# A change to a kernel

A Trainium2 kernel in raw Bass. Each change is traced through the code before it is run; then its result is given, and at the end why.

## The inputs

The reference program's inputs, by name, type and shape:

~~~text
L0_attn_inputs: float32 [1, 2048, 128]
L0_attn_Wq: float32 [128, 128]
L0_attn_bq: float32 [128]
L0_attn_Wk: float32 [128, 128]
L0_attn_bk: float32 [128]
L0_attn_Wv: float32 [128, 128]
L0_attn_bv: float32 [128]
L0_attn_Wo: float32 [128, 128]
L0_attn_bo: float32 [128]
L0_ffn_in_proj_w: float32 [384, 128]
L0_ffn_in_proj_b: float32 [384]
L0_ffn_out_proj_w: float32 [128, 128]
L0_ffn_out_proj_b: float32 [128]
L0_ffn_gate_w: float32 [8, 128]
L0_ffn_gate_b: float32 [8]
L0_ffn_expert_w: float32 [8, 128, 128]
L0_ffn_expert_b: float32 [8, 128]
L0_ffn_ln1_w: float32 [128]
L0_ffn_ln1_b: float32 [128]
L0_ffn_ln2_w: float32 [128]
L0_ffn_ln2_b: float32 [128]
L1_attn_norm_w: float32 [128]
L1_attn_in_proj_w: float32 [772, 128]
L1_attn_conv_w: float32 [512, 4]
L1_attn_conv_b: float32 [512]
L1_attn_dt_bias: float32 [4]
L1_attn_A_log: float32 [4]
L1_attn_D: float32 [4]
L1_attn_ssm_norm_w: float32 [256]
L1_attn_out_proj_w: float32 [128, 256]
L1_attn_post_norm_w: float32 [128]
L1_attn_gate_w: float32 [344, 128]
L1_attn_up_w: float32 [344, 128]
L1_attn_down_w: float32 [128, 344]
L1_ffn_gate_w: float32 [16, 128]
L1_ffn_expert_bias: float32 [16]
L1_ffn_w_gate: float32 [16, 128, 128]
L1_ffn_w_up: float32 [16, 128, 128]
L1_ffn_w_down: float32 [16, 128, 128]
L1_ffn_shared_gate_w: float32 [128, 128]
L1_ffn_shared_up_w: float32 [128, 128]
L1_ffn_shared_down_w: float32 [128, 128]
~~~

## The kernel

This version passes the check below. Parts that the changes do not touch are left out, as marked.

~~~python
from contextlib import ExitStack
import numpy as np
import concourse.bass as bass
from concourse import mybir
F32 = mybir.dt.float32
BF16 = mybir.dt.bfloat16
F32R = mybir.dt.float32r
I32 = mybir.dt.int32
ALU = mybir.AluOpType
ACT = mybir.ActivationFunctionType
AX_X = mybir.AxisListType.X
P = 128
S = 2048
E = 128
# ... lines 15 to 21 left out
NEG = -1.0e30
# ... lines 23 to 29 left out
DI = 2 * E
NS = 128
MH = 4
HD = DI // MH
CONV = 4
# ... lines 35 to 40 left out
for _name, _n in (("wq", E), ("wk", E), ("wv", E), ("wo", E),
                  ("fq", E), ("fk", E), ("fv", E), ("fo", E), ("fg", NE), ("fe", NE * E),
                  ("mxbc", DI + 2 * NS), ("mzdt", DI + MH), ("mo", 2 * E), ("mg", INTER), ("mu", INTER),
# ... lines 44 to 61 left out
for _name, _n in (("bv", E), ("bo", E), ("fbv", E), ("fbo", E), ("ln1w", E), ("ln1b", E), ("ln2w", E),
                  ("ln2b", E), ("fgb", NE), ("dtb", MH), ("alog", MH), ("dskip", MH), ("ebias", RE)):
# ... lines 64 to 68 left out
for _name, _n in (("ident", P), ("upto", P), ("after", P), ("ones", P),
# ... lines 70 to 83 left out
    def sb(self, ctx, name, shape, dt=F32, side=None):
        return ctx.enter_context(self.nc.sbuf_tensor(name, shape, dt, side=side))
# ... lines 86 to 93 left out
    def r(self, name):
        a, b = R_COLS[name]
        return self.R[:, a:b]
    def k(self, name):
        a, b = K_COLS[name]
        return self.K[:, a:b]
# ... lines 100 to 103 left out
def load_stage(g, aps):
# ... lines 105 to 108 left out
    with nc.Block() as block:
# ... lines 110 to 122 left out
        def _(act):
# ... lines 124 to 127 left out
            nc.scalar.copy(g.ident_r[:], g.k("ident")).then_inc(const_ready, 1)
            fill_spread(g, g.q_spread, Q_PARTS, const_ready)
def fill_spread(g, spread, which, done):
    heads = g.k("ident").rearrange("p (h d) -> p h d", d=D)
# ... lines 132 to 134 left out
def front_stage(g, pre, wq, wk, bq, bk, first, rope, tail=None, eps=1e-5):
    nc = g.nc
    with ExitStack() as ctx:
# ... lines 138 to 153 left out
        ps = ctx.enter_context(nc.psum_tensor(pre + "front_ps", [P, 8, 512], F32))
        S_ = lambda name: g.sem(pre + name)
        sel_clear, sel_in, v_ones = S_("k_spread_clear"), S_("k_spread_in"), S_("v_ones")
        xt_ps, xt_sb, xrt_ps, xrt_sb = S_("xt_ps"), S_("xt_sb"), S_("xrt_ps"), S_("xrt_sb")
        qk_ps, high_in, cut_done, low_in = S_("qk_ps"), S_("qk_high"), S_("qk_cut"), S_("qk_low")
        if rope:
            trig, cs_done, sw_left, sw_right, roped = S_("rope_tables"), S_("rope_cos"), S_("rope_left"), S_("rope_right"), S_("roped")
# ... lines 161 to 177 left out
        with nc.Block() as block:
# ... lines 179 to 206 left out
            def _(pe):
# ... lines 208 to 220 left out
                def turn_x(b):
# ... lines 222 to 224 left out
                    for i in range(4):
                        mm = pe.transpose(bank[:, P * i:P * i + P], g.X[:, 4 * b + i, :], g.k("ident"))
                    mm.then_inc(xt_ps, 1)
                def turn_r(b):
                    bank = open_slot(("r", b))
                    pe.wait_ge(roped, b + 1)
                    for i in range(4):
                        mm = pe.transpose(bank[:, P * i:P * i + P], XR[:, 4 * b + i, :], g.k("ident"))
# ... lines 233 to 241 left out
                def heads(b):
                    if b:
                        pe.wait_ge(a_done, b)
                    for i in range(4):
                        t = 4 * b + i
                        for n in range(NG):
                            mm = pe.transpose(ps[:, i, P * n:P * n + P], g.OT[:, n, P * t:P * t + P], g.k("ident"))
                    mm.then_inc(o_ps, 1)
                def turn_a(b):
# ... lines 251 to 253 left out
                    for i in range(4):
                        mm = pe.transpose(ps[:, 4, P * i:P * i + P], A[:, b % 2, i, :], g.k("ident"))
# ... lines 256 to 404 left out
class AttentionPlan:
    EARLY, AHEAD, FIRST_AHEAD, CUT_AFTER = 2, 4, 1, 8
    def __init__(self, causal):
# ... lines 408 to 415 left out
        self.before = stream[:cuts[0]]
        self.halves = [[] for _ in range(2 * len(self.steps))]
        for u in range(last):
            part, n_halves, x = stream[cuts[u]:cuts[u + 1]], 2 * self.key_tiles(u), 0
            n_max = sum(one[0] == "max" for one in part)
            for one in part:
                at = min(n_halves - 1, x * n_halves // max(1, n_max))
                self.halves[2 * self.first[u] + at].append(one)
# ... lines 424 to 470 left out
    def after(self, stream, one):
        at, n = stream.index(one) + 1, 0
        ahead = self.AHEAD if one[1] else self.FIRST_AHEAD
        while n < ahead and at < len(stream):
            n += stream[at][0] == "max"
            at += 1
        return at
# ... lines 478 to 487 left out
def attention_stage(g, pre, causal, wq, wv, bq, bv):
# ... lines 489 to 492 left out
    with ExitStack() as ctx:
# ... lines 494 to 510 left out
        ring_ps, ring_read = g.sem(pre + "ring_filled"), g.sem(pre + "ring_read")
# ... lines 512 to 534 left out
        with nc.Block() as block:
            @block.gpsimd
            def _(pool):
                pool.memset(shift[:].bitcast(F32), 0.0).then_inc(cleared, 1)
                bias = g.r(bv).rearrange("p (h d) -> p h d", d=D).unsqueeze(1).to_broadcast([P, 4, H, D])
                for b in range(NB):
                    pool.wait_ge(ring_read, plan.query_at[("value", b)] + 1)
# ... lines 542 to 549 left out
                for u in range(1, len(units)):
                    if u % NG == 2 and u + 2 < len(units):
                        late_rest(units[u + 2][0])
                    pool.wait_ge(ring_read, plan.query_at[("turn", u)] + 1)
# ... lines 554 to 559 left out
            def _(pe):
                def maximum(one):
# ... lines 562 to 566 left out
                    diag = causal and b == P * (qt + 1)
                    if q == 0 and c == 0:
                        pe.wait_ge(ring_read, plan.query_at[("query", u, jp)] + 1)
                    if q == 0 and u < NG:
                        pe.wait_ge(ring_read, plan.query_at[("spread", 2 * n + jp, c)] + 1)
                    if k >= 2:
                        pe.wait_ge(max_read, k - 1)
                    for x in range(2):
                        rows = slice(64 * x, 64 * x + 64)
                        mm = pe.matmul(ps1[:, k % 2, x, 0:b - a], q_open[rows, u % 2, jp, P * q:P * q + P],
                                       g.KA[rows, 2 * n + jp, a:b], start=True, stop=not diag)
                    if diag:
# ... lines 579 to 584 left out
                def query(one):
# ... lines 586 to 588 left out
                    if r >= RING:
                        pe.wait_ge(ring_read, r - RING + 1)
# ... lines 591 to 597 left out
                def turn(one):
                    u = one[1]
                    r = plan.query_at[one]
                    if r >= RING:
                        pe.wait_ge(ring_read, r - RING + 1)
# ... lines 603 to 609 left out
                def ring_slot(one):
                    r = plan.query_at[one]
                    if r >= RING:
                        pe.wait_ge(ring_read, r - RING + 1)
# ... lines 614 to 644 left out
                def scores(st, j):
# ... lines 646 to 648 left out
                    lo, diag = low(u, s), causal and s >= 4 * i
# ... lines 650 to 652 left out
                    if freed(r):
                        pe.wait_ge(ring_read, freed(r))
                    rows = slice(64 * x, 64 * x + 64)
                    mm = pe.matmul(bank(r)[:, lo:512], g.KA[rows, 2 * n + jp, P * s:P * s + P],
                                   q_shift[rows, u % 2, jp, lo:512], start=True, stop=not diag)
                    if diag:
# ... lines 659 to 662 left out
                def sums(st):
# ... lines 664 to 670 left out
                    pe.wait_ge(ring_read, plan.exp_at[("exp", st, HG - 1)] + 1)
# ... lines 672 to 696 left out
            def _(act):
# ... lines 698 to 701 left out
                for r, one in enumerate(plan.act_work):
                    act.wait_ge(ring_ps, r + 1)
                    if one[0] == "spread":
                        _, n, b = one
                        nc.scalar.activation(g.KA[:, n, 512 * b:512 * b + 512], ps2[:, r % RING, :], ACT.Identity,
                                             bias=g.c("shift_rows", n % 2)).then_inc(ring_read, 1)
                        continue
                    if one[0] == "value":
                        nc.scalar.copy(head_values(one[1]),
                                       ps2[:, r % RING, :].rearrange("p (t h d) -> p t h d", t=4, d=D)).then_inc(ring_read, 1)
                        continue
                    if one[0] == "late":
# ... lines 714 to 718 left out
                        act.nop().then_inc(ring_read, 1)
                        continue
                    if one[0] == "query":
# ... lines 722 to 724 left out
                        nc.scalar.copy(q_open[:, u % 2, jp, :], ps2[:, r % RING, :]).then_inc(ring_read, 1)
                        continue
                    if one[0] == "turn":
# ... lines 728 to 730 left out
                        nc.scalar.copy(shift_row[:, u % 2, :], ps2[:, r % RING, :]).then_inc(ring_read, 1)
# ... lines 732 to 737 left out
                    nc.scalar.activation(probs[:, st % 2, j, lo:512], bank(r)[:, lo:512],
                                         ACT.Exp, scale=SCALE).then_inc(ring_read, 1)
# ... lines 740 to 743 left out
            def _(dve):
                dve.wait_ge(cleared, 1)
                for one in plan.dve_work:
# ... lines 747 to 760 left out
                    if one[0] == "shift":
                        dve.wait_ge(ring_read, plan.query_at[("turn", 0)] + 1)
# ... lines 763 to 783 left out
class Count:
    def __init__(self, sem):
        self.sem, self.n = sem, 0
    def up(self, ins):
        ins.then_inc(self.sem, 1)
        self.n += 1
        return self.n
def token_stats(dve, src, st, mv, var, eps, stepped, var_done):
    for i in range(4):
        at = stepped.up(dve.bn_stats(st[:, i, :], src[:, i, :]))
    dve.wait_ge(stepped.sem, at)
    for i in range(4):
        at = stepped.up(dve.bn_aggr(mv[:, i, :], st[:, i, :]))
    dve.wait_ge(stepped.sem, at)
# ... lines 798 to 801 left out
def apply_norm(nc, dst, src, rstd, nb, done):
    for i in range(4):
        nc.scalar.activation(dst[:, i, :], src[:, i, :], ACT.Identity, scale=rstd[:, i:i + 1],
                             bias=nb[:, i:i + 1]).then_inc(done, 1)
class StepSizes:
    def __init__(self, g, ctx, pre, half):
        self.g, self.tok = g, slice(8 * half, 8 * half + 8)
        self.first = 8 * half
        self.small = g.sb(ctx, pre + "small", [P, 6, 8, MH])
# ... lines 811 to 813 left out
    def logits(self, pe, bank):
        g = self.g
        for t in range(8):
            at = CONV - 1 + P * (self.first + t)
            mm = pe.matmul(bank[:, MH * t:MH * t + MH], g.UT[:, at:at + P], g.w("mzdt")[:, DI:DI + MH], start=True, stop=True)
        return mm
    def sums(self, pe, bank):
        g = self.g
        pe.wait_ge(self.a_done, 1)
        for n, name in enumerate(("upto", "after", "ones")):
            mm = pe.matmul(bank[:, 8 * MH * n:8 * MH * (n + 1)], g.k(name),
                           g.a[:, self.tok, :].rearrange("p c h -> p (c h)"), start=True, stop=True)
        return mm
    def then(self, dve, ins):
        dve.wait_ge(self.steps.sem, self.steps.up(ins))
    def raw(self, dve, src):
        g, small, dt = self.g, self.small, self.g.dt[:, self.tok, :]
        self.then(dve, dve.tensor_tensor(dt, src.rearrange("p (c h) -> p c h", h=MH), over_tiles(g.r("dtb"), 8), ALU.add))
# ... lines 832 to 858 left out
    def decays(self, act, src, done):
        dst = self.g.decay[:, :, self.tok, :].rearrange("p n c h -> p n (c h)")
        act.activation(dst, src.rearrange("p (n k) -> p n k", n=3), ACT.Exp).then_inc(done, 1)
def attention_tail_stage(g, pre, wo, bo, eps=1e-5):
    nc = g.nc
    DVE_E, ACT_E = 4, NE - 4
    with ExitStack() as ctx:
# ... lines 866 to 873 left out
        ps = ctx.enter_context(nc.psum_tensor(pre + "tail_ps", [P, 8, 512], F32))
# ... lines 875 to 905 left out
        ms_step, u_scaled, u_mean, u_done, ut_ps, ut_sb, ut_clear = (g.sem("u_" + x) for x in (
            "step", "scale", "mean", "tokens", "turned", "copied", "cleared"))
# ... lines 908 to 911 left out
        with nc.Block() as block:
# ... lines 913 to 917 left out
            def _(pe):
                def heads(b):
                    if b:
                        pe.wait_ge(a_done, b)
                    for i in range(4):
                        t = 4 * b + i
                        for n in range(NG):
                            mm = pe.transpose(ps[:, i, P * n:P * n + P], g.OT[:, n, P * t:P * t + P], g.k("ident"))
                    mm.then_inc(o_ps, 1)
                def turn(b):
# ... lines 928 to 930 left out
                    for i in range(4):
                        mm = pe.transpose(ps[:, 4, P * i:P * i + P], A[:, b % 2, i, :], g.k("ident"))
# ... lines 933 to 947 left out
                def turn_x1(b):
# ... lines 949 to 951 left out
                    for i in range(4):
                        mm = pe.transpose(ps[:, 6, P * i:P * i + P], g.X1[:, 4 * b + i, :], g.k("ident"))
# ... lines 954 to 963 left out
                def turn_comb(b):
# ... lines 965 to 969 left out
                    for i in range(4):
                        mm = pe.transpose(ps[0:NE, 6, P * i:P * i + P], comb[:, 4 * b + i, :], g.k("ident"))
# ... lines 972 to 995 left out
                def add_scaled(t):
                    i = t % 4
                    pe.wait_ge(e_scaled, ACT_E * (t + 1))
                    for e in range(ACT_E):
                        mm = pe.matmul(ps[:, 7, P * i:P * i + P], g.k("ident"), scaled[:, t % 2, e, :],
# ... lines 1001 to 1011 left out
                def turn_u(b):
# ... lines 1013 to 1017 left out
                    for i in range(4):
                        mm = pe.transpose(ps[:, 6, P * i:P * i + P], U[:, b % 2, i, :], g.k("ident"))
# ... lines 1020 to 1034 left out
                sizes.sums(pe, ps[:, 3, 8 * MH:]).then_inc(sums_ps, 1)
# ... lines 1036 to 1076 left out
            def _(act):
# ... lines 1078 to 1094 left out
                def scale(t):
# ... lines 1096 to 1100 left out
                    for e in range(ACT_E):
                        nc.scalar.activation(scaled[:, t % 2, e, :], ps[:, 2 * (t % 3) + 1, P * e:P * e + P], ACT.Copy,
                                             scale=comb[:, t, DVE_E + e:DVE_E + e + 1]).then_inc(e_scaled, 1)
# ... lines 1104 to 1114 left out
                def copy_ut(b):
                    act.wait_ge(ut_ps, b + 1)
                    at = CONV - 1 + 512 * b
                    nc.scalar.activation(g.UT[:, at:at + 512], ps[:, 6, :], ACT.Identity, scale=g.c("mnorm")).then_inc(ut_sb, 1)
# ... lines 1119 to 1128 left out
                for b in range(NB):
                    for i in range(4):
                        if b == 0 and i == 0:
                            copy_ct(0)
                        scale(4 * b + i)
# ... lines 1134 to 1152 left out
                sizes.decays(nc.scalar, ps[:, 3, 8 * MH:32 * MH], decays)
# ... lines 1154 to 1157 left out
            def _(dve):
# ... lines 1159 to 1186 left out
                def then(ins):
                    dve.wait_ge(gate_step, gating.up(ins))
# ... lines 1189 to 1260 left out
                sizes.raw(dve, ps[:, 3, 0:8 * MH])
# ... lines 1262 to 1270 left out
class MixerChain:
    ROWS = [min(P, INTER - P * n) for n in range(3)]
    def __init__(self, g, ctx, m):
        self.g, self.m = g, m
        sb = lambda name, shape: g.sb(ctx, "t3_" + name, shape)
# ... lines 1276 to 1279 left out
        self.junk = sb("squares", [P, 2, DI])
# ... lines 1281 to 1287 left out
        S_ = lambda x: g.sem("t3_" + x)
        self.squares, self.sums_in, self.rms_done = S_("squares"), S_("mean_squares"), S_("rms")
        self.turned, self.xs_sb, self.o_ps, self.y_done, self.xy_done = (
            S_("xs_turned"), S_("xs_copied"), S_("out_ps"), S_("y"), S_("x_plus_y"))
        self.squares2, self.sums2, self.rms2 = S_("squares2"), S_("mean_squares2"), S_("rms2")
        self.scaled, self.n_ps, self.n_sb = S_("scaled"), S_("n_turned"), S_("n_copied")
        self.gate_ps, self.up_ps, self.acted3, self.hid3_done, self.down3 = (
            S_("gate3"), S_("up3"), S_("silu3"), S_("hid3"), S_("down3"))
        self.stepped, self.sum_done, self.var1, self.rstd1, self.nb1, self.applied = (
            S_(x) for x in ("step", "sum", "var", "rstd", "mean", "applied"))
        self.stats = Count(self.stepped)
    def power(self, pool, dst, src, due, b, done):
        pool.wait_ge(due, b + 1)
        pool.tensor_tensor(dst, src, self.g.half[:, 0:4], ALU.pow).then_inc(done, 1)
# ... lines 1302 to 1308 left out
    def turn_xs(self, pe, b, A, B):
        for n, bank in enumerate((A, B)):
            for i in range(4):
                mm = pe.transpose(bank[:, P * i:P * i + P], self.m.xs[:, 4 * b + i, P * n:P * n + P], self.g.k("ident"))
# ... lines 1313 to 1320 left out
    def turn_n(self, pe, b, B):
        pe.wait_ge(self.scaled, b + 1)
        for i in range(4):
            mm = pe.transpose(B[:, P * i:P * i + P], self.normed[:, i, :], self.g.k("ident"))
# ... lines 1325 to 1342 left out
        mm.then_inc(self.down3, 1)
    def square(self, act, b):
        for i in range(4):
            if 4 * b + i >= 2:
                act.wait_ge(self.squares, 4 * b + i - 1)
            act.activation(self.junk[:, i % 2, :], self.m.xs[:, 4 * b + i, :], ACT.Square,
                           accum_out=self.ss[:, 0, b, i:i + 1]).then_inc(self.squares, 1)
    def copy_xs(self, act, b, A, B):
        for n in range(2):
            act.wait_ge(self.turned, 2 * b + n + 1)
            if b and n == 0:
                act.wait_ge(self.o_ps, b)
            act.activation(self.xsT[:, n, :], (A, B)[n], ACT.Identity, scale=self.g.c("mssm", n)).then_inc(self.xs_sb, 1)
    def square2(self, act, b):
        act.wait_ge(self.y_done, 4 * b + 4)
        if b == 0:
            act.wait_ge(self.squares, 4)
        for i in range(4):
            if 4 * b + i >= 2:
                act.wait_ge(self.squares2, 4 * b + i - 1)
            act.activation(self.junk[:, i % 2, 0:E], self.g.Y[:, 4 * b + i, :], ACT.Square,
                           accum_out=self.ss[:, 1, b, i:i + 1]).then_inc(self.squares2, 1)
    def copy_n(self, act, b, B):
        act.wait_ge(self.n_ps, b + 1)
        act.activation(self.NT[:], B, ACT.Identity, scale=self.g.c("mpost")).then_inc(self.n_sb, 1)
    def silu3(self, act, b, n, A):
        r = self.ROWS[n]
        act.wait_ge(self.gate_ps, 3 * b + n + 1)
        if b and n == 0:
            act.wait_ge(self.down3, b)
        act.activation(self.hid3[0:r, n, :], A[0:r, :], ACT.Silu).then_inc(self.acted3, 1)
    def apply(self, nc, b):
        nc.scalar.wait_ge(self.nb1, b + 1)
        apply_norm(nc, self.g.X[:, 4 * b:4 * b + 4, :], self.g.Y[:, 4 * b:4 * b + 4, :], self.rstd[:, 0, b, :],
                   self.nb[:, 0, b, :], self.applied)
    def mean_squares(self, dve, b, eps):
        dve.wait_ge(self.squares, 4 * b + 4)
        dve.tensor_scalar(self.ss[:, 0, b, :], self.ss[:, 0, b, :], 1.0 / DI, eps, ALU.mult, ALU.add).then_inc(self.sums_in, 1)
    def residual(self, dve, b, A):
        dve.wait_ge(self.o_ps, b + 1)
        dve.wait_ge(self.rms_done, b + 1)
        for i in range(4):
            dve.scalar_tensor_tensor(out=self.g.Y[:, 4 * b + i, :], in0=A[:, P * i:P * i + P],
                                     scalar=self.rms[:, 0, b, i:i + 1], in1=self.g.X[:, 4 * b + i, :],
                                     op0=ALU.mult, op1=ALU.add).then_inc(self.y_done, 1)
    def mean_squares2(self, dve, b, eps):
        dve.wait_ge(self.squares2, 4 * b + 4)
        dve.tensor_scalar(self.ss[:, 1, b, :], self.ss[:, 1, b, :], 1.0 / E, eps, ALU.mult, ALU.add).then_inc(self.sums2, 1)
    def scale(self, dve, b):
        dve.wait_ge(self.rms2, b + 1)
        dve.wait_ge(self.y_done, 4 * b + 4)
        if b:
            dve.wait_ge(self.n_ps, b)
        dve.tensor_tensor(self.normed[:], self.g.Y[:, 4 * b:4 * b + 4, :], over_cols(self.rms[:, 1, b, :], E),
                          ALU.mult).then_inc(self.scaled, 1)
    def gated(self, dve, b, n, B):
        r, k = self.ROWS[n], 3 * b + n
        dve.wait_ge(self.up_ps, k + 1)
        dve.wait_ge(self.acted3, k + 1)
        dve.tensor_tensor(self.hid3[0:r, n, :], self.hid3[0:r, n, :], B[0:r, :], ALU.mult).then_inc(self.hid3_done, 1)
    def add_mlp(self, dve, b, A, eps):
        y = self.g.Y[:, 4 * b:4 * b + 4, :]
        dve.wait_ge(self.down3, b + 1)
        dve.wait_ge(self.xy_done, b + 1)
        dve.tensor_tensor(y, y, A.rearrange("p (q e) -> p q e", e=E), ALU.add).then_inc(self.sum_done, 1)
        dve.wait_ge(self.sum_done, b + 1)
        token_stats(dve, y, self.st[:, 0, b], self.mv[:, 0, b], self.var[:, 0, b, :], eps, self.stats, self.var1)
    def mean(self, dve, b):
        dve.wait_ge(self.rstd1, b + 1)
        minus_mean(dve, self.mv[:, 0, b], self.rstd[:, 0, b, :], self.nb[:, 0, b, :], self.nb1)
def state_space_stage(g, m, t, eps=1e-5, eps_rms=1e-6):
    nc = g.nc
    C = NT
    ITEMS, COPY_B, COPY_C, X0, X1, T_X0, Z0, T_X1, Z1, T_B = 9, 0, 1, 2, 3, 4, 5, 6, 7, 8
    with ExitStack() as ctx:
        sb = lambda name, shape: g.sb(ctx, "mx_" + name, shape)
        taps = sb("taps", [P, CONV, DI])
        pad = sb("pad", [P, 2, CONV - 1 + S])
        xbc = sb("xbc", [P, 2, 4, 512])
        z = sb("z", [P, 2, 4, DI])
# ... lines 1423 to 1429 stand in the diff
        sums_sb = sb("decay_sums", [P, 24 * MH])
        al = sb("al", [P, 4, MH, P])
        seg = sb("seg", [P, 8, MH, P])
        gm = sb("gm", [P, 2, P])
        states = sb("states", [P, 4, DI])
        carry = sb("carry", [P, DI])
        ps = ctx.enter_context(nc.psum_tensor("mx_ps", [P, 8, 512], F32))
        S_ = lambda name: g.sem("mx_" + name)
        rows_in, taps_in, pad_clear = S_("rows_in"), S_("taps"), S_("pad_cleared")
        sums_in, decays = S_("sums_copied"), S_("decays")
        ring_ps, ring_read = S_("ring_filled"), S_("ring_read")
        silu_x, conv_step, conv_done, silu_bc = S_("silu_x"), S_("conv_step"), S_("conv"), S_("silu_bc")
        xd_done, xs_done, al_done = S_("xd"), S_("xs"), S_("al")
# ... lines 1443 to 1448 stand in the diff
        y_bank = lambda c: ps[:, 6 + c % 2, :]
        U0 = CONV - 1
        cols = lambda n: slice(512 * n, 512 * n + 512)
        heads2 = lambda v, x: v[:, :, P * x:P * x + P].rearrange("p t (h w) -> p t h w", h=2)
        with nc.Block() as block:
            @block.sync
            def _(sp):
                sp.dma_start(rows, g.aps["conv_rows"].rearrange("(k c) -> k c", k=CONV).partition_broadcast(P))\
                    .then_inc(rows_in, 16)
                sp.dma_start(g.XA[:, :, 0:X_FIRST, :], experts_of(g)[:, :, 0:X_FIRST, :]).then_inc(g.experts_in, 16)
                sp.dma_start(g.XA[:, :, X_FIRST, :], experts_of(g)[:, :, RE, :]).then_inc(g.experts_in, 16)
            @block.gpsimd
            def _(pool):
                pool.memset(pad[:, :, 0:U0], 0.0).then_inc(pad_clear, 1)
                pool.wait_ge(rows_in, 16)
                pool.tensor_tensor(taps[:], rows, g.w("mxbc")[:, 0:DI].unsqueeze(1).to_broadcast([P, CONV, DI]),
                                   ALU.mult).then_inc(taps_in, 1)
                t.pool_chain(pool, 0)
            @block.tensor
            def _(pe):
                def slot(n, item):
                    k = ITEMS * n + item
                    if k >= 2:
                        pe.wait_ge(ring_read, k - 1)
                    return ring(k)
                def project(n, item):
                    at = 2 + item
                    pe.matmul(slot(n, item), g.w("mxbc")[:, P * at:P * at + P], g.UT[:, U0 + 512 * n:U0 + 512 * n + 512],
                              start=True, stop=True).then_inc(ring_ps, 1)
                def convolve(n, x):
                    bank = slot(n, X0 + x)
                    if n == 0 and x == 0:
                        pe.wait_ge(taps_in, 1)
                    for k in range(CONV):
                        mm = pe.matmul(bank, taps[:, k, P * x:P * x + P], g.UT[:, 512 * n + k:512 * n + k + 512],
                                       start=(k == 0), stop=(k == CONV - 1))
                    mm.then_inc(ring_ps, 1)
                def gate(n, half):
                    bank = slot(n, (Z0, Z1)[half])
                    for i in range(2):
                        t = U0 + P * (4 * n + 2 * half + i)
                        mm = pe.matmul(bank[:, DI * i:DI * i + DI], g.UT[:, t:t + P], g.w("mzdt")[:, 0:DI],
                                       start=True, stop=True)
                    mm.then_inc(ring_ps, 1)
                def turn_x(n, x):
                    bank = slot(n, (T_X0, T_X1)[x])
                    pe.wait_ge(silu_x, 2 * n + x + 1)
                    for i in range(4):
                        mm = pe.transpose(bank[:, P * i:P * i + P], xbc[:, n % 2, x, P * i:P * i + P], g.k("ident"))
                    mm.then_inc(ring_ps, 1)
                def turn_b(n):
                    bank = slot(n, T_B)
                    pe.wait_ge(silu_bc, 2 * n + 1)
                    for i in range(4):
                        mm = pe.transpose(bank[:, P * i:P * i + P], xbc[:, n % 2, 2, P * i:P * i + P], g.k("ident"))
                    mm.then_inc(ring_ps, 1)
                def decays_of(c):
                    pe.wait_ge(al_done, MH * (c + 1))
                    if c == 12:
                        pe.wait_ge(t.y_done, 4)
                    if c == 13:
                        pe.wait_ge(t.n_sb, 1)
                    if c >= 2:
                        pe.wait_ge(exp_done, c - 1)
                    pe.matmul(d_bank(c), g.k("after"), al[:, c % 4].rearrange("p h i -> p (h i)"),
                              start=True, stop=True).then_inc(d_ps, 1)
                def scores(c):
                    n, i = c // 4, c % 4
                    tok = slice(P * i, P * i + P)
                    pe.wait_ge(silu_bc, 2 * n + 2)
                    if c >= 2:
                        pe.wait_ge(state_done, c - 1)
                    if c == 1:
                        sizes.logits(pe, s_bank(c)[:, P + DI:])
                    if c == 5:
                        sizes.sums(pe, s_bank(c)[:, P + DI + 8 * MH:])
                    mm = pe.matmul(s_bank(c)[:, 0:P], xbc[:, n % 2, 2, tok], xbc[:, n % 2, 3, tok], start=True, stop=True)
                    if c + 1 < C:
                        pe.wait_ge(ring_read, ITEMS * n + T_B + 1)
                        pe.wait_ge(xs_done, n + 1)
                        mm = pe.matmul(s_bank(c)[:, P:P + DI], btok[:, n % 2, i, :], xs[:, n % 2, i, :],
                                       start=True, stop=True)
                    mm.then_inc(sc_ps, 1)
                def outputs(c):
# ... lines 1533 to 1540 stand in the diff
                        pe.matmul(y_bank(c)[:, HD * h:HD * h + HD], seg[:, c % 8, h, :],
                                  xd[:, n % 2, i, HD * h:HD * h + HD], start=False, stop=(h == MH - 1))
                    if c:
                        pe.wait_ge(state_done, c)
                    else:
                        pe.wait_ge(cleared, 1)
                    pe.matmul(y_bank(c)[:, DI:2 * DI], xbc[:, n % 2, 3, P * i:P * i + P], states[:, c % 4, :],
                              start=True, stop=True).then_inc(y_ps, 1)
                project(0, COPY_B)
                project(0, COPY_C)
                decays_of(0)
                convolve(0, 0)
                convolve(0, 1)
                turn_x(0, 0)
                gate(0, 0)
                turn_x(0, 1)
                gate(0, 1)
                turn_b(0)
                for c in range(1, 4):
                    decays_of(c)
                scores(0)
                for b in range(NB):
                    n = b + 1
                    for i in range(4):
                        c = 4 * b + i
                        if n < NB and i == 0:
                            project(n, COPY_B)
                            project(n, COPY_C)
                        if c == 8:
                            pe.wait_ge(exp_done, 12)
                            pe.wait_ge(y_out, 4)
                            t.turn_xs(pe, 0, d_bank(0), d_bank(1))
                        if c == 9:
                            t.project(pe, 0, d_bank(0))
                        if n < NB and i == 1:
                            convolve(n, 0)
                        if n < NB and i == 2:
                            convolve(n, 1)
                            turn_x(n, 0)
                        if n < NB and i == 3:
                            gate(n, 0)
                            turn_x(n, 1)
                            gate(n, 1)
                            turn_b(n)
                        if c == 11:
                            t.turn_n(pe, 0, d_bank(1))
                        if i < 3:
                            scores(c + 1)
                        if c == 12:
                            pe.wait_ge(ring_read, ITEMS * NB)
                        if 12 <= c < 15:
                            t.gate_up(pe, 0, c - 12, ring(0), ring(1))
                        outputs(c)
                        if n < NB and i == 3:
                            for k in range(4):
                                decays_of(4 * n + k)
                            scores(4 * n)
                t.project_down(pe, 0, ring(0))
            @block.scalar
            def _(act):
                def copy_pad(n, x):
                    act.wait_ge(ring_ps, ITEMS * n + x + 1)
                    nc.scalar.copy(pad[:, x, U0 + 512 * n:U0 + 512 * n + 512], ring(ITEMS * n + x)).then_inc(ring_read, 1)
# ... lines 1604 to 1626 stand in the diff
                    if n >= 2:
                        act.wait_ge(y_out, 4 * (n - 2) + 4)
                    nc.scalar.activation(z[:, n % 2, 2 * half:2 * half + 2, :].rearrange("p t c -> p (t c)"), ring(k),
                                         ACT.Silu).then_inc(ring_read, 1)
                def copy_b(n):
                    k = ITEMS * n + T_B
                    act.wait_ge(ring_ps, k + 1)
                    if n >= 2:
                        act.wait_ge(sc_ps, 4 * (n - 2) + 4)
                    nc.scalar.copy(btok[:, n % 2].rearrange("p t c -> p (t c)"), ring(k)).then_inc(ring_read, 1)
                def spread_a(c):
                    if c >= 4:
                        act.wait_ge(d_ps, c - 3)
                    if c >= 8:
                        act.wait_ge(sizes.a_done, 1)
                    for h in range(MH):
                        nc.scalar.activation(al[:, c % 4, h, :], g.k("upto"), ACT.Copy,
                                             scale=a[:, c, h:h + 1]).then_inc(al_done, 1)
                def exponent(c):
                    act.wait_ge(d_ps, c + 1)
                    if c >= 8:
                        act.wait_ge(y_ps, c - 7)
                    nc.scalar.activation(seg[:, c % 8].rearrange("p h i -> p (h i)"), d_bank(c), ACT.Exp).then_inc(exp_done, 1)
                spread_a(0)
                act.wait_ge(pad_clear, 1)
                copy_pad(0, 0)
                copy_pad(0, 1)
                exponent(0)
                spread_a(1)
                spread_a(2)
                silu_conv(0, 0)
# ... lines 1658 to 1666 stand in the diff
                for c in range(1, 4):
                    exponent(c)
                for b in range(NB - 1):
                    n = b + 1
                    copy_pad(n, 0)
                    copy_pad(n, 1)
                    if n == 3:
                        act.wait_ge(y_out, 4)
                        t.square(nc.scalar, 0)
                        t.copy_xs(nc.scalar, 0, d_bank(0), d_bank(1))
                    for c in range(4 * n, 4 * n + 4):
                        spread_a(c)
                        if c == 14:
                            t.square2(nc.scalar, 0)
                    if b == 0:
                        sizes.exp_raw(nc.scalar)
                        sizes.log(nc.scalar)
                    if b == 1:
                        act.wait_ge(sums_in, 1)
                        sizes.decays(nc.scalar, sums_sb[:], decays)
                    silu_conv(n, 0)
# ... lines 1688 to 1696 stand in the diff
                        t.copy_n(nc.scalar, 0, d_bank(1))
                    for c in range(4 * n, 4 * n + 4):
                        exponent(c)
                for n in range(3):
                    t.silu3(nc.scalar, 0, n, ring(0))
                t.apply(nc, 0)
            @block.vector
            def _(dve):
                conv = Count(conv_step)
                def convolve(n, x):
                    out = xbc[:, n % 2, 2 + x, :]
                    tap = lambda k: pad[:, x, 512 * n + k:512 * n + k + 512]
                    dve.wait_ge(ring_read, ITEMS * n + x + 1)
                    if n >= 2:
                        dve.wait_ge(sc_ps, 4 * (n - 2) + 4)
                        dve.wait_ge(y_ps, 4 * (n - 2) + 4)
                    at = conv.up(dve.tensor_scalar(out, tap(CONV - 1), g.c("mconv", CONV * (2 + x) + CONV - 1),
                                                   g.c("mconvb", 2 + x), ALU.mult, ALU.add))
                    for k in range(CONV - 1):
                        dve.wait_ge(conv_step, at)
                        ins = dve.scalar_tensor_tensor(out=out, in0=tap(k), scalar=g.c("mconv", CONV * (2 + x) + k),
                                                       in1=out, op0=ALU.mult, op1=ALU.add)
                        if k < CONV - 2:
                            at = conv.up(ins)
                    ins.then_inc(conv_done, 1)
                def values(n, x):
                    k = ITEMS * n + (T_X0, T_X1)[x]
                    dve.wait_ge(ring_ps, k + 1)
                    if n >= 2:
                        dve.wait_ge(y_ps, 4 * (n - 2) + 4)
                    scale = dt[:, 4 * n:4 * n + 4, 2 * x:2 * x + 2].unsqueeze(3).to_broadcast([P, 4, 2, HD])
                    dve.tensor_tensor(heads2(xd[:, n % 2], x), ring(k).rearrange("p (t h w) -> p t h w", t=4, h=2), scale,
                                      ALU.mult).then_inc(xd_done, 1)
                def decayed(n):
                    dve.wait_ge(xd_done, 2 * n + 2)
                    if n:
                        dve.wait_ge(sc_ps, 4 * (n - 2) + 4 if n >= 2 else 1)
                    if n == 2:
                        dve.wait_ge(decays, 1)
                    scale = decay[:, 1, 4 * n:4 * n + 4, :].rearrange("p t h -> p (t h)")
                    dve.tensor_tensor(xs[:, n % 2].rearrange("p t (h w) -> p (t h) w", h=MH),
                                      xd[:, n % 2].rearrange("p t (h w) -> p (t h) w", h=MH), over_cols(scale, HD),
                                      ALU.mult).then_inc(xs_done, 1)
                def weigh(c):
                    dve.wait_ge(sc_ps, c + 1)
                    if c >= 2:
                        dve.wait_ge(w_done, c - 1)
                    dve.tensor_tensor(gm[:, c % 2], s_bank(c)[:, 0:P], g.k("upto"), ALU.mult).then_inc(gm_done, 1)
                    dve.wait_ge(gm_done, c + 1)
                    dve.wait_ge(exp_done, c + 1)
                    dve.tensor_tensor(seg[:, c % 8], seg[:, c % 8], gm[:, c % 2].unsqueeze(1).to_broadcast([P, MH, P]),
                                      ALU.mult).then_inc(w_done, 1)
                def carry_on(c):
                    if c == 0:
                        dve.wait_ge(cleared, 1)
                    else:
                        dve.wait_ge(state_done, c)
                    head = lambda v: v.rearrange("p (h w) -> p h w", h=MH)
                    dve.tensor_tensor(head(carry[:]), head(states[:, c % 4, :]), over_cols(decay[:, 2, c, :], HD),
                                      ALU.mult).then_inc(carried, 1)
                    dve.wait_ge(carried, c + 1)
                    if c >= 3:
                        dve.wait_ge(y_ps, c - 2)
                    dve.tensor_tensor(states[:, (c + 1) % 4, :], carry[:], s_bank(c)[:, P:P + DI], ALU.add)\
                       .then_inc(state_done, 1)
                def finish(c):
                    n, i = c // 4, c % 4
                    dve.wait_ge(y_ps, c + 1)
                    y = m.xs[:, c, :]
                    dve.tensor_tensor(y.rearrange("p (h w) -> p h w", h=MH),
                                      y_bank(c)[:, DI:2 * DI].rearrange("p (h w) -> p h w", h=MH),
                                      over_cols(decay[:, 0, c, :], HD), ALU.mult).then_inc(y_scaled, 1)
                    dve.wait_ge(y_scaled, c + 1)
                    dve.tensor_tensor(y, y, y_bank(c)[:, 0:DI], ALU.add).then_inc(y_sum, 1)
                    dve.wait_ge(y_sum, c + 1)
                    if i % 2 == 0:
                        dve.wait_ge(ring_read, ITEMS * n + (Z0, Z1)[i // 2] + 1)
                    dve.tensor_tensor(y, y, z[:, n % 2, i, :], ALU.mult).then_inc(y_out, 1)
                dve.memset(states[:, 0, :], 0.0).then_inc(cleared, 1)
                convolve(0, 0)
# ... lines 1777 to 1780 left out
                for b in range(NB):
                    n = b + 1
                    for i in range(4):
# ... lines 1784 to 1787 left out
                        if c == 1:
                            sizes.raw(dve, s_bank(c)[:, P + DI:P + DI + 8 * MH])
                        if c == 5:
                            dve.tensor_copy(sums_sb[:], s_bank(c)[:, P + DI + 8 * MH:]).then_inc(sums_in, 1)
# ... lines 1792 to 1803 left out
                        if c == 11:
                            t.scale(dve, 0)
                        if c >= 13:
                            t.gated(dve, 0, c - 13, ring(1))
# ... lines 1808 to 1815 left out
                t.add_mlp(dve, 0, ring(0), eps)
                t.mean(dve, 0)
def mixer_tail_stage(g, m, t, out, eps=1e-5, eps_rms=1e-6):
# ... lines 1819 to 1826 left out
    with ExitStack() as ctx:
# ... lines 1828 to 1841 left out
        ps = ctx.enter_context(nc.psum_tensor("t3_ps", [P, 8, 512], F32))
        A, B = ps[:, 6, :], ps[:, 7, :]
        S_ = lambda x: g.sem("t3_" + x)
        x_ps, x_sb, logits, sig = S_("x_turned"), S_("x_copied"), S_("logits"), S_("sigmoid")
        routed, choice, c_turned, c_sb = (S_(x) for x in ("route_step", "choice", "c_turned", "c_copied"))
        c_out, c_in = S_("c_stored"), [S_("c_spread%d" % n) for n in range(4)]
        gu_ps, acted, used, h_done, down = (S_(x) for x in ("gate_up", "silu", "used", "hid", "down"))
        out_sb, back, fin, var2, rstd2, nb2, sent = (S_(x) for x in ("out_copied", "back", "fin", "fvar", "frstd", "fmean", "final"))
        stored, xb_in = S_("stored"), S_("later_experts_in")
        blk = lambda t, b: t[:, 4 * b:4 * b + 4, :]
        four = lambda v: v.rearrange("p (q e) -> p q e", e=E)
        with nc.Block() as block:
# ... lines 1854 to 1888 left out
            def _(pe):
# ... lines 1890 to 1899 left out
                def turn_x(b):
                    pe.wait_ge(applied, 4 * b + 4)
                    for i in range(4):
                        mm = pe.transpose(B[:, P * i:P * i + P], g.X[:, 4 * b + i, :], g.k("ident"))
# ... lines 1904 to 1910 left out
                def turn_c(b):
                    pe.wait_ge(choice, b + 1)
                    for i in range(4):
                        mm = pe.transpose(B[0:RE, P * i:P * i + P], score[:, i, :], g.k("ident"))
                    mm.then_inc(c_turned, 1)
                def turn_back(b):
# ... lines 1917 to 1922 left out
                    for i in range(4):
                        mm = pe.transpose(A[:, P * i:P * i + P], outT[:, P * i:P * i + P], g.k("ident"))
# ... lines 1925 to 2032 left out
            def _(dve):
                stats = t.stats
                routing = Count(routed)
                def choose(b):
                    def then(ins):
                        dve.wait_ge(routed, routing.up(ins))
                    dve.wait_ge(sig, b + 1)
                    then(dve.tensor_tensor(ranked[:], score[:], over_tiles(g.r("ebias"), 4), ALU.add))
                    for i in range(4):
                        at = routing.up(dve.max(top[:, i, :], ranked[:, i, :]))
                    dve.wait_ge(routed, at)
                    for i in range(4):
                        at = routing.up(dve.match_replace(left[:, i, :], top[:, i, :], ranked[:, i, :], NEG))
                    dve.wait_ge(routed, at)
# ... lines 2047 to 2085 left out
                for b in range(NB):
                    c = b + 1
                    for x in range(NX):
# ... lines 2089 to 2101 left out
                        if x == 5:
                            t.scale(dve, c)
# ... lines 2104 to 2117 left out
def layers(nc, aps, out):
    with ExitStack() as ctx:
# ... lines 2120 to 2143 left out
        with ExitStack() as octx:
# ... lines 2145 to 2149 left out
            g.dt = g.sb(ctx, "dt", [P, NT, MH])
            g.a = g.sb(ctx, "a", [P, NT, MH])
            g.decay = g.sb(ctx, "decay", [P, 3, NT, MH])
            g.Aneg = g.sb(ctx, "Aneg", [P, MH])
# ... lines 2154 to 2158 left out
        with ExitStack() as mctx:
            m = Mamba()
            m.xs = g.sb(mctx, "m_xs", [P, NT, DI])
# ... lines 2162 to 2167 left out
def host_layout(inputs):
# ... lines 2169 to 2174 left out
    parts = {
# ... lines 2176 to 2178 left out
        "mxbc": mw[DI:2 * DI + 2 * NS].T, "mzdt": np.concatenate([mw[0:DI], mw[2 * DI + 2 * NS:]]).T,
# ... lines 2180 to 2192 left out
    rows = {
# ... lines 2194 to 2196 left out
        "alog": f[m + "A_log"], "dskip": f[m + "D"], "ebias": f[r + "expert_bias"],
# ... lines 2198 to 2204 left out
    consts = {
        "ident": np.eye(P), "mask_qk": np.where(i[None, :] > i[:, None], NEG, 0.0),
# ... lines 2207 to 2210 left out
    for name in ("ident", "mask_qk", "mask_kq"):
# ... lines 2212 to 2220 left out
    return {
# ... lines 2222 to 2226 left out
        "conv_rows": c32(f[m + "conv_w"][0:DI].T.reshape(-1)),
# ... lines 2228 to 2241 left out
~~~

## The check

Each version is built for the chip and then run in the instruction-level simulator with its race detector on. The run must end, and the outputs must be finite and agree with the reference within bounds. A version can fail by a data race, a semaphore race, a deadlock, NaN or inf, wrong values, a read of memory that it has not written, or a refusal by the build. The simulator fills memory that was never written with NaN and refuses most reads of bytes that still belong to an earlier tile.

## Change 1, to the kernel above

~~~diff
--- before.py
+++ after.py
@@ -1423,7 +1423,7 @@
         rows = z[:, 0]
         xd = sb("xd", [P, 2, 4, DI])
         xs = sb("xs", [P, 2, 4, DI])
-        skip = sb("skip", [P, 2, 4, DI])
+        diag = sb("skip_diag", [P, 2, P])
         btok = sb("btok", [P, 2, 4, NS])
         dt, a, decay = g.dt, g.a, g.decay
         sizes = StepSizes(g, ctx, "mx_", 1)
@@ -1443,6 +1443,7 @@
         d_ps, exp_done, sc_ps, gm_done, w_done = S_("d_ps"), S_("exp"), S_("scores_ps"), S_("gm"), S_("weights")
         cleared, carried, state_done = S_("state_cleared"), S_("carried"), S_("state")
         y_ps, y_scaled, y_sum, y_out = S_("y_ps"), S_("y_scaled"), S_("y_sum"), S_("y_out")
+        diag_in = S_("skip_diag_in")
         ring = lambda k: ps[:, k % 2, :]
         d_bank = lambda c: ps[:, 2 + c % 2, :]
         s_bank = lambda c: ps[:, 4 + c % 2, :]
@@ -1533,8 +1534,11 @@
                     n, i = c // 4, c % 4
                     if c >= 2:
                         pe.wait_ge(y_out, c - 1)
-                    pe.wait_ge(ring_read, ITEMS * n + T_X1 + 1)
-                    pe.matmul(y_bank(c)[:, 0:DI], g.k("ident"), skip[:, n % 2, i, :], start=True, stop=False)
+                    if c == 0:
+                        pe.wait_ge(diag_in, MH)
+                    for x in range(2):
+                        pe.matmul(y_bank(c)[:, P * x:P * x + P], xbc[:, n % 2, x, P * i:P * i + P], diag[:, x, :],
+                                  start=(x == 0), stop=False)
                     pe.wait_ge(w_done, c + 1)
                     pe.wait_ge(xd_done, 2 * n + 2)
                     for h in range(MH):
@@ -1604,23 +1608,23 @@
                 def silu_conv(n, x):
                     k = ITEMS * n + X0 + x
                     act.wait_ge(ring_ps, k + 1)
+                    if n >= 2:
+                        act.wait_ge(y_ps, 4 * (n - 2) + 4)
                     nc.scalar.activation(xbc[:, n % 2, x, :], ring(k), ACT.Silu, bias=g.c("mconvb", x)).then_inc(silu_x, 1)
                     act.wait_ge(silu_x, 2 * n + x + 1)
                     act.nop().then_inc(ring_read, 1)
                 def silu_taps(n, x):
                     act.wait_ge(conv_done, 2 * n + x + 1)
                     nc.scalar.activation(xbc[:, n % 2, 2 + x, :], xbc[:, n % 2, 2 + x, :], ACT.Silu).then_inc(silu_bc, 1)
-                def skips(n, x):
-                    k = ITEMS * n + (T_X0, T_X1)[x]
+                def turned_read(n, x):
                     act.wait_ge(xd_done, 2 * n + x + 1)
-                    if n >= 2:
-                        act.wait_ge(y_ps, 4 * (n - 2) + 4)
-                    for h in range(2):
-                        src = ring(k).rearrange("p (t c) -> p t c", c=P)[:, :, HD * h:HD * h + HD]
-                        at = 2 * x + h
-                        ins = nc.scalar.activation(skip[:, n % 2, :, HD * at:HD * at + HD], src, ACT.Copy,
-                                                   scale=g.r("dskip")[:, at:at + 1])
-                    ins.then_inc(ring_read, 1)
+                    act.wait_ge(ring_read, ITEMS * n + (T_X0, T_X1)[x])
+                    act.nop().then_inc(ring_read, 1)
+                def fill_diag():
+                    for h in range(MH):
+                        at = HD * (h % 2)
+                        nc.scalar.activation(diag[:, h // 2, at:at + HD], g.k("ident")[:, at:at + HD], ACT.Copy,
+                                             scale=g.r("dskip")[:, h:h + 1]).then_inc(diag_in, 1)
                 def silu_z(n, half):
                     k = ITEMS * n + (Z0, Z1)[half]
                     act.wait_ge(ring_ps, k + 1)
@@ -1658,9 +1662,10 @@
                 silu_conv(0, 1)
                 silu_taps(0, 0)
                 silu_taps(0, 1)
-                skips(0, 0)
+                fill_diag()
+                turned_read(0, 0)
                 silu_z(0, 0)
-                skips(0, 1)
+                turned_read(0, 1)
                 silu_z(0, 1)
                 copy_b(0)
                 spread_a(3)
@@ -1688,9 +1693,9 @@
                     silu_conv(n, 1)
                     silu_taps(n, 0)
                     silu_taps(n, 1)
-                    skips(n, 0)
+                    turned_read(n, 0)
                     silu_z(n, 0)
-                    skips(n, 1)
+                    turned_read(n, 1)
                     silu_z(n, 1)
                     copy_b(n)
                     if n == 3:
~~~

### Trace

1. The hunks, in the diff's order.
- Buffers: `skip` [P,2,4,DI] (8192 B per partition) goes, and `diag` [P,2,P] (1024 B) comes.
- A semaphore `diag_in` is added.
- PE `outputs(c)`: the `ring_read` wait and the identity matmul over `skip` go. A wait on `diag_in` at c=0 and two matmuls from `xbc[:, n%2, x, ...]` and `diag[:, x, :]` into 128 columns each of bank 6+c%2 come.
- ACT `silu_conv`: a `y_ps` wait for n>=2.
- ACT `skips` becomes `turned_read` (two waits and a nop on `ring_read`), and `fill_diag` is new.
- ACT call lists: `fill_diag()` once before `turned_read(0, 0)`, and `turned_read` in each place of `skips`, in the prologue and in the loop.

2. Buffers. The stage shrinks by 7168 B per partition, so no space sum is needed. `rows = z[:, 0]` does not move relative to `z`. The printed users of `skip` were `skips` and `outputs`, and both are rewritten. The total of semaphores cannot be formed, because `g.sem` is left out; one is added.

3. Is every byte of `diag` written? MH=4 and HD=64. h=0 writes [0, 0:64], h=1 writes [0, 64:128], h=2 writes [1, 0:64] and h=3 writes [1, 64:128]. All 256 columns are covered. Each call copies identity columns scaled by `g.r("dskip")[:, h:h+1]`, the same source the old `skips` used per head. ACT reads and writes SBUF in fp32 with a [P,1] scale, which is legal. The four instructions each increment `diag_in`, and the wait for MH=4 needs all of them. PE reads `diag` only in `outputs`, after the wait at c=0, and it is never rewritten.

4. Is the new product the old value? `xbc[:, n%2, x, P*i:P*i+P]` is [channel, token] and is the stationary operand. `diag[:, x, :]` is [channel, channel]. The output [token, c] is then x[c, token] times the diagonal entry c. Column c of half x is channel 128x+c, head 2x+c//64, and `fill_diag` placed dskip of head h at half h//2, columns 64(h%2). The old path transposed the same `xbc` block, scaled it by `dskip` of head `2 * x + h` and put it at `HD * at`, the same columns. The values agree.

5. PSUM flags in bank 6+c%2. x=0 has start=True on columns 0:128. By the Trainium skill's PSUM page, such a matmul clears the written-bits of the whole 2 KiB bank over the quadrants written, here all four. Does x=1 with start=False add onto columns 128:256 left from c-2? Their bits have just been cleared, so it overwrites them and sets the bits. The four head matmuls at 64h then add to all 256 columns. The state matmul on 256:512 with start=True clears bits again, but not data, and comes last. At c=0 the same overwrite applies, so nothing left in the bank enters. Matmuls land in issue order, so the clear precedes x=1.

6. RAW on `xbc` slots 0 and 1. The writer is ACT `silu_conv`, with `.then_inc(silu_x, 1)`. PE has already waited in `turn_x(n, x)`: `silu_x, 2 * n + x + 1`. For n=0 both turns precede `outputs(0)`. For n=1 they run at c=2 and c=3, before `outputs(4)`. For n=3 they run at c=10 and c=11, before `outputs(12)`. This closes.

7. WAR on the same slots. The reads now last until `outputs(4n+3)`. For n=2 `silu_conv` waits `y_ps >= 4`. `y_ps` is raised by the last matmul of `outputs`, so 4 means c=0..3 are finished, all readers of n=0. For n=3 the wait is 8, meaning c=4..7. For n=0 and n=1 the slots are fresh. The `turn_x` reads of n-2 are earlier on PE. The guard is exact.

8. Can that wait close a cycle? ACT reaches `silu_conv(2, 0)` after `copy_pad(2, 0)`, which waits `ring_ps >= 19`. Item 18 is projected at c=4, after `outputs(3)` on PE. At n=3 `copy_pad(3, 0)` waits for 28, projected at c=8, after `outputs(7)`. Matmuls complete in order, so `y_ps` of 4 or 8 is already reached. No new cycle appears.

9. `ring_read` accounting. The items are 0,1 pads, 2,3 convolutions, T_X0=4, Z0=5, T_X1=6, Z1=7, T_B=8. `turned_read(n, 0)` waits `ring_read >= 9n+4`, the count after items 0..3, all incremented earlier by ACT, then raises it to 9n+5. `silu_z(n, 0)` gives 9n+6. `turned_read(n, 1)` waits for exactly 9n+6 and raises to 9n+7; Z1 gives 9n+8 and copy_b 9n+9. For n=0 the waits are 4 and 6, for n=3 they are 31 and 33. The total stays 36, as PE's `ITEMS * NB` wait asks.

10. Does the nop signal too soon? The skill warns that a nop's increment does not follow from completion of engine work. Here the DVE read is covered by `xd_done, 2 * n + x + 1`. Earlier ACT reads of the ring are covered by the `ring_read` wait, notably Z0 before the T_X1 nop. Without that wait, DVE `finish` waiting 9n+6 could not be fooled by T_X1, and with it PE's reuse of a bank is ordered too. The nop ties to no unfinished read.

11. What did PE's removed `ring_read, ITEMS * n + T_X1 + 1` wait guard besides `skip`? `outputs` reads `seg` (`w_done, c + 1`), `xd` (`xd_done, 2 * n + 2`), `states` (`state_done` or `cleared`) and `xbc` row 3 (`silu_bc, 2 * n + 2` in `scores`). The y bank is freed by `y_out, c - 1`. `btok` has its own wait in `scores`. Nothing printed hangs on it.

12. What did the removed `y_ps` wait in `skips` guard? It guarded `skip`, and a `y_ps` wait of the same value now stands earlier on ACT. `silu_z` keeps `y_out` and `copy_b` keeps `sc_ps`.

13. Startup cycle: `fill_diag` needs only constants, and sits after `silu_taps(0, 1)`, which waits on DVE `convolve`. The Z0 and T_X1 slots need `turned_read(0, 0)`, which needs `values(0, 0)`, which needs `turn_x(0, 0)` at slot 4 (`ring_read >= 3`). DVE lines 1777 to 1780 are left out, but the old `skips` waited on the same `xd_done` value at that place. PE meets `diag_in` only in `outputs(0)`, after `scores(1)`, none of which `fill_diag` waits for.

14. Weighing. The riskiest new access is PE's late read of `xbc` x rows against `silu_conv(n+2)`, closed by `act.wait_ge(y_ps, 4 * (n - 2) + 4)`. Next is the start=False write at x=1, closed by the bank-wide clear at x=0. No fault was found, so the forecast is a pass, with residual doubt about the semaphore total and how the builder views the flags.

Verdict before the run: it passes the check (chance of passing: 92 in 100).

### Result

The version passed the check. It also gave the right result on a Trainium2 chip.

## Why change 1 passed

A near version failed with a semaphore race:

~~~text
SemaphoreRace: PE (I-18051) waits for semaphore $138 mx_ring_read >= 6, which can be met by Activation (I-18586) (incremented it to 6) and also by Activation (I-18588) (incremented it to 7): on hardware the wait may pass after either.
~~~

From that version to this one:

~~~diff
--- before.py
+++ after.py
@@ -1619,4 +1619,5 @@
                 def turned_read(n, x):
                     act.wait_ge(xd_done, 2 * n + x + 1)
+                    act.wait_ge(ring_read, ITEMS * n + (T_X0, T_X1)[x])
                     act.nop().then_inc(ring_read, 1)
                 def fill_diag():
~~~

The weak place is the `act.nop()` that replaced the last `skips` activation as the `ring_read` increment. For n=0, x=1 it follows `silu_z(0, 0)`, which raises the count from 5 to 6. The `xd_done` wait covers only the DVE read of the T_X1 bank and says nothing about that activation. The PSUM page of the Trainium skill states the rule: a nop runs on the sequencer, which waits only for earlier instructions to be dispatched, not completed. The nop's increment could therefore make the 6 while `silu_z` still reads its bank.

The only printed PE wait for 6 is in `slot`, at k=7: `pe.wait_ge(ring_read, k - 1)` for `gate(0, 1)`. It reuses bank 1, which is the Z0 bank (5 % 2). The message names PE waiting for `>= 6`, with Activation I-18586 to 6 and I-18588 to 7; these are likely `silu_z(0, 0)` and the nop. An early pass would let the matmul overwrite what `silu_z` reads.

The added `act.wait_ge(ring_read, ITEMS * n + (T_X0, T_X1)[x])` waits for 6 at x=1, so the nop can only make 7. In the kernel before the change, the increment sat on an activation in ACT's strict FIFO.

The trace in hindsight. The forecast was right. Steps 9 and 10 decided it: exact waits of 9n+4 and 9n+6, and "notably Z0 before the T_X1 nop". Step 13 is false in "The Z0 and T_X1 slots need `turned_read(0, 0)`": Z0 is k=5 and waits for 4, which the nop of `silu_conv(0, 1)` supplies; only T_X1, k=6, waits for 5. Its conclusion stands. Step 13 also leaned on left-out DVE lines. Step 10 gives no reason why `finish` is safe; the reason is that `scores(4n)` waits for 9n+9 before `y_ps` can reach 4n+1. Step 14 ranks the `xbc` read above the nop, though the near version broke at the nop. The result settles the doubts about the semaphore total and the start flags.

To carry over. When an engine instruction that carried a semaphore increment is replaced by a nop, check that the nop waits for every earlier increment of that semaphore by unfinished work on the same engine, or is ordered after each wait that counts such an increment but not the nop's, as well as that it waits for its own reader.
